# Decoder layer with self-attention, cross-attention, shared and routed experts

A Trainium2 kernel in Tile, and a series of changes to it. Each change is traced through the code, then its result is given.

The kernel holds the residual of 896 tokens as seven SBUF tiles `xs[t]` of 128 rows by 512 columns. Each tile is normalised by `ln_stats`, `ln_rstd` and `ln_apply`, which transposes it on TensorE through a PSUM tile of pool `mm` and copies it into `xn1`. Self-attention then runs over four groups of four heads, with many products formed as seven block products from sums that GpSimd and VectorE prepare; cross-attention, the shared expert and the routed experts follow. Weights and their sums pass through rotating slots of pools such as `weights` and `w_sums`. Tile derives semaphores from reads and writes, and the tags' slot counts bound how far work may run ahead.

## The inputs

The reference program's inputs, by name, type and shape:

~~~text
x: float32 [8, 112, 512]
ctx_2048: float32 [8, 375, 512]
L0_attn_W_K: float32 [16, 128, 512]
L0_attn_W_Q: float32 [16, 128, 512]
L0_attn_W_V: float32 [16, 128, 512]
L0_attn_W_O: float32 [512, 2048]
L0_xattn_Wq: float32 [512, 512]
L0_xattn_Wk: float32 [512, 512]
L0_xattn_Wv: float32 [512, 512]
L0_ffn_gate_w: float32 [8, 512]
L0_ffn_expert_gate: float32 [8, 352, 512]
L0_ffn_expert_up: float32 [8, 352, 512]
L0_ffn_expert_down: float32 [8, 512, 352]
L0_ffn_shared_gate: float32 [704, 512]
L0_ffn_shared_up: float32 [704, 512]
L0_ffn_shared_down: float32 [512, 704]
~~~

## The kernel

This version passes the check below. Parts that the changes do not touch are left out, as marked.

~~~python
from contextlib import ExitStack, nullcontext
import concourse.bass as bass
import concourse.tile as tile
from concourse import mybir
from concourse._compat import with_exitstack
F32 = mybir.dt.float32
I32 = mybir.dt.int32
AF = mybir.ActivationFunctionType
ALU = mybir.AluOpType
AX = mybir.AxisListType
P = 128
B, S, D = 8, 112, 512
NT = B * S
TT = NT // P
SP = P - S
ND = D // P
HALF = NT // 2
H, DH = 16, 128
GH = 4
NG = H // GH
M, MC = 375, 125
NM = M // MC
XH, XD = 32, 16
GW = 32
VW = 32
E, TOPK, FF = 8, 2, 352
FCH = ((0, 128), (128, 128), (256, 96))
SH = 704
SL = 64
NE = NT // SL
NU = (NT * TOPK - E) // SL + E
NS = (NU + 1) // 2
NU = 2 * NS
LN_EPS, RMS_EPS = 1e-5, 1e-6
C_ID = 0
C_MASK = C_ID + P
C_TRI = C_MASK + S
C_EO = C_TRI + E * E
C_UP = C_EO + 2
C_STEP = C_UP + P
C_INC = C_STEP + NE
C_TILE = C_INC + E * E
C_SUM = C_TILE + NU
C_END = C_SUM + E
def seq(ap, b):
    if b:
        return ap[..., (b - 1) * P : (b - 1) * P + S]
    axes = " ".join("abcd"[: len(ap.shape) - 1])
    return ap.rearrange(f"{axes} (t i) -> {axes} t i", t=TT)[..., S:]
def like_seq(ap, b):
    if b:
        return ap
    axes = " ".join("abcd"[: len(ap.shape) - 1])
    return ap.rearrange(f"{axes} (t i) -> {axes} t i", t=TT)
@with_exitstack
def decoder_layer(
    ctx: ExitStack, tc: tile.TileContext, x, ctxT, wqk, wv_all, wo, wx, wgate, wsgu, wsd, wegu, wed_a, wed_b, consts, out
):
    nc = tc.nc
    PSUM = bass.MemoryType.PSUM
    cpool = ctx.enter_context(tc.tile_pool(name="const", bufs=1))
    dpool = ctx.enter_context(tc.tile_pool(name="dram", bufs=1, space=bass.MemoryType.DRAM))
    xpool = ctx.enter_context(tc.tile_pool(name="resid", bufs=1))
    lnpool = ctx.enter_context(tc.tile_pool(name="ln", bufs=2))
    wpool = ctx.enter_context(tc.tile_pool(name="weights", bufs=3))
    mm = ctx.enter_context(tc.tile_pool(name="mm", bufs=4, space=PSUM))
    sc = ctx.enter_context(tc.tile_pool(name="sc", bufs=4, space=PSUM))
    attention = ctx.enter_context(ExitStack())
    xnpool = attention.enter_context(tc.tile_pool(name="normed", bufs=1))
    ctxpool = attention.enter_context(tc.tile_pool(name="ctx", bufs=2))
    cst = cpool.tile([P, C_END], F32, name="cst")
    ident = cst[:, C_ID : C_ID + P]
    mask = cst[:S, C_MASK : C_MASK + S]
    tri = cst[:, C_TRI : C_TRI + E * E]
    eps_ln = cpool.tile([P, 1], F32, name="eps_ln")
    nc.vector.memset(eps_ln, LN_EPS)
    eps_rms = cpool.tile([P, 1], F32, name="eps_rms")
    nc.vector.memset(eps_rms, RMS_EPS)
    xs = []
    for t in range(TT):
        r = xpool.tile([P, D], F32, name=f"x{t}")
        (nc.scalar if t % 2 else nc.sync).dma_start(out=r, in_=x[t * P : (t + 1) * P, :])
        xs.append(r)
    nc.gpsimd.dma_start(out=cst, in_=consts)
    gw = cpool.tile([P, ND, GW], F32, name="gw")
    ones = cpool.tile([P, P], F32, name="ones")
    nc.vector.memset(ones, 1.0)
    zeros = cpool.tile([P, D], F32, name="zeros")
    nc.gpsimd.memset(zeros, 0.0)
    slots = dpool.tile([NS * P, D], F32, name="slots")
    routed = dpool.tile([NS * P, D], F32, name="routed")
    def psum(pool, name):
        return pool.tile([P, 512], F32, tag=pool.name, name=name)
    def load_w(pool, src, name):
        t = pool.tile([P, 4, 512], F32, tag="w", name=name)
        nc.sync.dma_start(out=t, in_=src)
        return t
    def load_ctx(b):
        t = ctxpool.tile([P, ND, M], F32, name=f"ctx{b}", tag="ctx")
        with tc.issue_after(first_weights):
            nc.sync.dma_start(out=t, in_=ctxT[b])
        return t
    def load_shared(i):
        w = load_w(wpool, wsgu[i], f"sw{i}")
        return w.rearrange("p c (i k f) -> p c i k f", i=2, k=2)
    def ln_begin(name):
        return lnpool.tile([P, TT, 2], F32, tag="mv", name=f"mv_{name}")
    def ln_stats(mv, t):
        st = lnpool.tile([P, 6], F32, tag="st", name="st")
        nc.vector.bn_stats(st, xs[t])
        nc.vector.bn_aggr(mv[:, t, :], st)
    def ln_rstd(mv, lo, hi):
        rs = lnpool.tile([P, TT], F32, tag="rs", name="rs")
        nc.scalar.activation(rs[:, lo:hi], mv[:, lo:hi, 1], AF.Sqrt, bias=eps_ln)
        nc.vector.reciprocal(rs[:, lo:hi], rs[:, lo:hi])
        return rs
    def ln_normed(mv, rs, t):
        xn = lnpool.tile([P, D], F32, tag="xn", name="xn")
        nc.vector.tensor_scalar(xn, xs[t], mv[:, t, 0:1], rs[:, t : t + 1], ALU.subtract, ALU.mult)
        return xn
    def ln_apply(mv, rs, t, xnT):
        xn = ln_normed(mv, rs, t)
        pt = psum(mm, "ln_t")
        for c in range(ND):
            nc.tensor.transpose(pt[:, c * P : (c + 1) * P], xn[:, c * P : (c + 1) * P], ident)
        nc.scalar.copy(xnT[:, :, t * P : (t + 1) * P], pt.rearrange("p (c s) -> p c s", c=ND))
    xn1 = xnpool.tile([P, ND, NT], F32, tag="xnT", name="xn1")
    mv1 = ln_begin("1")
    def norm1(lo, hi):
        for t in range(lo, hi):
            ln_stats(mv1, t)
        return [ln_rstd(mv1, lo, hi)] * (hi - lo)
    rs1 = norm1(0, 2) + norm1(2, 4)
    for t in range(4):
        ln_apply(mv1, rs1[t], t, xn1)
    mv2 = ln_begin("2")
    with ExitStack() as sa:
        wvpool = sa.enter_context(tc.tile_pool(name="weights_vo", bufs=2))
        xcp = sa.enter_context(tc.tile_pool(name="x_sums", bufs=1))
        wcp = sa.enter_context(tc.tile_pool(name="w_sums", bufs=3))
        up = sa.enter_context(tc.tile_pool(name="part", bufs=2))
        qkp = sa.enter_context(tc.tile_pool(name="qk", bufs=1))
        vp = sa.enter_context(tc.tile_pool(name="v", bufs=TT))
        v0p = sa.enter_context(tc.tile_pool(name="v0", bufs=2))
        sp = sa.enter_context(tc.tile_pool(name="soft", bufs=3))
        zp = sa.enter_context(tc.tile_pool(name="z", bufs=1))
        def softmax(b, qT, kT, q0):
            ps = psum(sc, "s")
            for h in range(GH):
                nc.tensor.matmul(
                    like_seq(ps[:S, h * S : (h + 1) * S], b),
                    qT[:, h, (b - 1) * P : (b - 1) * P + S] if b else q0[:, h, :],
                    seq(kT[:, h, :], b),
                    start=True,
                    stop=True,
                )
            s = sp.tile([S, GH, S], F32, tag="s", name="s", bufs=5)
            nc.vector.scalar_tensor_tensor(
                out=s,
                in0=ps[:S, : GH * S].rearrange("q (h p) -> q h p", h=GH),
                scalar=float(DH) ** -0.5,
                in1=mask[:, None, :].to_broadcast([S, GH, S]),
                op0=ALU.mult,
                op1=ALU.add,
            )
            mx = sp.tile([S, GH], F32, tag="mx", name="mx")
            nc.vector.tensor_reduce(mx, s, AX.X, ALU.max, negate=True)
            sm = sp.tile([S, GH], F32, tag="sm", name="sm")
            for h in range(GH):
                nc.scalar.activation(s[:, h, :], s[:, h, :], AF.Exp, bias=mx[:, h : h + 1], accum_out=sm[:, h : h + 1])
            return s, sm
        def normalise(s, sm):
            nc.vector.reciprocal(sm, sm)
            nc.gpsimd.tensor_tensor(s, s, sm[:, :, None].to_broadcast([S, GH, S]), ALU.mult)
            return s
        def turn(s):
            pt = psum(sc, "pT")
            for h in range(GH):
                nc.tensor.transpose(pt[:S, h * S : (h + 1) * S], s[:, h, :], ident[:S, :S])
            sT = sp.tile([S, GH, S], F32, tag="sT", name="sT")
            nc.scalar.copy(sT, pt[:S, : GH * S].rearrange("p (h q) -> p h q", h=GH))
            return sT
        def weighted(b, sT, v, zT):
            pz = psum(sc, "z")
            for h in range(GH):
                nc.tensor.matmul(
                    pz[:, h * S : (h + 1) * S],
                    v[:S, h * DH : (h + 1) * DH],
                    sT[:, h, :],
                    start=True,
                    stop=True,
                )
            nc.vector.tensor_copy(
                seq(zT, b), like_seq(pz[:, : GH * S].rearrange("p (h q) -> p h q", h=GH), b)
            )
        xc = xcp.tile([P, 4, 2, HALF], F32, name="xc")
        def token_sums():
            a11, a12 = xn1[:, 0:2, :HALF], xn1[:, 2:4, :HALF]
            a21, a22 = xn1[:, 0:2, HALF:], xn1[:, 2:4, HALF:]
            nc.vector.tensor_tensor(xc[:, 0], a21, a22, ALU.add)
            nc.vector.tensor_tensor(xc[:, 1], xc[:, 0], a11, ALU.subtract)
            nc.vector.tensor_tensor(xc[:, 2], a11, a21, ALU.subtract)
            nc.vector.tensor_tensor(xc[:, 3], a12, xc[:, 1], ALU.subtract)
        ends = xcp.tile([P, ND, P], F32, name="ends")
        def token_ends():
            nc.gpsimd.tensor_copy(
                ends.rearrange("p c (k i) -> p c k i", k=2),
                xn1.rearrange("p c (k i) -> p c k i", k=2)[:, :, :, : P // 2],
            )
        def pair_of_heads(w, h, dst, pool):
            b11, b12 = w[:, h, : D // 2], w[:, h + 1, : D // 2]
            b21, b22 = w[:, h, D // 2 :], w[:, h + 1, D // 2 :]
            t = wcp.tile([P, 4, D // 2], F32, tag="wc", name="wc")
            nc.gpsimd.tensor_tensor(t[:, 0], b12, b11, ALU.subtract)
            nc.gpsimd.tensor_tensor(t[:, 1], b22, t[:, 0], ALU.subtract)
            nc.gpsimd.tensor_tensor(t[:, 2], b22, b12, ALU.subtract)
            nc.gpsimd.tensor_tensor(t[:, 3], b21, t[:, 1], ALU.subtract)
            def product(wt, x):
                ps = psum(pool, "qk")
                for c in range(2):
                    nc.tensor.matmul(
                        ps[:, :HALF], wt[:, c * P : (c + 1) * P], x[:, c, :], start=(c == 0), stop=(c == 1)
                    )
                return ps[:, :HALF]
            def part(name):
                return up.tile([P, HALF], F32, tag=name, name=name)
            lo, hi = dst[:, h : h + 2, :HALF], dst[:, h : h + 2, HALF:]
            p1 = part("p1")
            nc.scalar.copy(p1, product(b11, xn1[:, 0:2, :HALF]))
            u2 = part("u2")
            nc.vector.tensor_tensor(u2, product(t[:, 1], xc[:, 1]), p1, ALU.add)
            p5 = part("p5")
            nc.scalar.copy(p5, product(t[:, 0], xc[:, 0]))
            u3 = part("u3")
            nc.vector.tensor_tensor(u3, product(t[:, 2], xc[:, 2]), u2, ALU.add)
            nc.gpsimd.tensor_tensor(hi[:, 1, :], p5, u3, ALU.add)
            nc.gpsimd.tensor_tensor(p5, p5, u2, ALU.add)
            nc.vector.tensor_tensor(lo[:, 0, :], product(b21, xn1[:, 2:4, :HALF]), p1, ALU.add)
            nc.vector.tensor_tensor(hi[:, 0, :], product(t[:, 3], xn1[:, 2:4, HALF:]), u3, ALU.add)
            nc.vector.tensor_tensor(lo[:, 1, :], product(b22, xc[:, 3]), p5, ALU.add)
        carried = []
        for g in range(NG):
            if g == 0:
                wq, wk = (wpool.tile([P, 4, 512], F32, tag="w", name=f"w{i}_0") for i in range(2))
                for h in range(GH):
                    for i, w in enumerate((wq, wk)):
                        nc.sync.dma_start(out=w[:, h, :], in_=wqk[i, g][:, h, :])
            else:
                wq, wk = (load_w(wpool, wqk[i, g], f"w{i}_{g}") for i in range(2))
            with tc.issue_after(carried[-1]) if g else nullcontext():
                wv = load_w(wvpool, wv_all[g], f"w2_{g}")
            wog = wvpool.tile([P, 4, 512], F32, tag="w", name=f"wo_{g}")
            load = nc.sync.dma_start(out=wog, in_=wo[g])
            if g == 0:
                first_weights = load.ins
                with tc.issue_after(first_weights):
                    nc.sync.dma_start(out=gw, in_=wgate)
                    nc.sync.dma_start(
                        out=slots.rearrange("(j p) d -> p j d", p=P),
                        in_=zeros[:, None, :].to_broadcast([P, NS, D]),
                    )
            qT = qkp.tile([P, GH, NT], F32, tag="qT", name="qT")
            kT = qkp.tile([P, GH, NT], F32, tag="kT", name="kT")
            zT = zp.tile([P, GH, NT], F32, tag="zT", name="zT")
            for h in range(0, GH, 2):
                for w, dst, pool in ((wq, qT, mm), (wk, kT, sc)):
                    if g == 0 and h == 0 and dst is qT:
                        for half in range(2):
                            cols = bass.ds(half * HALF, HALF)
                            for i in range(2):
                                ps = psum(mm, "qk")
                                for c in range(ND):
                                    nc.tensor.matmul(
                                        ps[:, :HALF],
                                        w[:, i, c * P : (c + 1) * P],
                                        xn1[:, c, cols],
                                        start=(c == 0),
                                        stop=(c == ND - 1),
                                    )
                                nc.scalar.copy(dst[:, i, cols], ps[:, :HALF])
                            if half == 0:
                                rs1 = norm1(4, TT)
                                for t in range(4, TT):
                                    ln_apply(mv1, rs1[t - 4], t, xn1)
                                token_sums()
                                token_ends()
                        continue
                    pair_of_heads(w, h, dst, pool)
            soft, turned, vals = {}, {}, {}
            vals[0] = v0p.tile([S, GH * DH], F32, tag="v0", name="v0")
            for t in range(TT):
                vals[t + 1] = vp.tile([P, GH * DH], F32, tag="v", name="v")
            def tail(t):
                nc.sync.dma_start(out=vals[0][t * SP : (t + 1) * SP, :], in_=vals[t + 1][S:, :])
            def values_left():
                ps = psum(mm, "v")
                n = P // 2
                for c in range(ND):
                    nc.tensor.matmul(ps, ends[:, c, :], wv[:, c, :], start=(c == 0), stop=(c == ND - 1))
                nc.scalar.copy(vals[1][:n, :], ps[:n, :])
                nc.scalar.copy(vals[4][n:, :], ps[n:, :])
                tail(3)
            wide = D // 2
            b11, b12 = wv[:, 0:2, :wide], wv[:, 0:2, wide:]
            b21, b22 = wv[:, 2:4, :wide], wv[:, 2:4, wide:]
            wt = [
                w[:, k : k + 2, :]
                for w in (wcp.tile([P, 4, wide], F32, tag="wc", name=f"wvs{i}") for i in range(2))
                for k in (0, 2)
            ]
            nc.gpsimd.tensor_tensor(wt[0], b12, b11, ALU.subtract)
            nc.gpsimd.tensor_tensor(wt[1], b22, wt[0], ALU.subtract)
            nc.gpsimd.tensor_tensor(wt[2], b22, b12, ALU.subtract)
            nc.gpsimd.tensor_tensor(wt[3], b21, wt[1], ALU.subtract)
            def values():
                n = P // 2
                for i in range(3):
                    lo = bass.ds(n + i * P, P)
                    hi = bass.ds(HALF + n + i * P, P)
                    high = vals[5 + i]
                    def product(x, cols, w):
                        ps = psum(mm, "v")
                        for c in range(2):
                            nc.tensor.matmul(ps[:, :wide], x[:, c, cols], w[:, c, :], start=(c == 0), stop=(c == 1))
                        return ps[:, :wide]
                    def part(name):
                        return up.tile([P, HALF], F32, tag=name, name=name)[:, :wide]
                    def low(cols, ps, p):
                        nc.vector.tensor_tensor(p, ps, p, ALU.add)
                        nc.sync.dma_start(out=vals[1 + i][n:, cols], in_=p[:n])
                        nc.sync.dma_start(out=vals[2 + i][:n, cols], in_=p[n:])
                        return nc.sync.dma_start(out=vals[0][i * SP : (i + 1) * SP, cols], in_=p[n - SP : n]).ins
                    p1 = part("p1")
                    nc.scalar.copy(p1, product(xn1[:, 0:2], lo, b11))
                    yield
                    u2 = part("u2")
                    nc.vector.tensor_tensor(u2, product(xc[:, 1], lo, wt[1]), p1, ALU.add)
                    yield
                    p5 = part("p5")
                    nc.scalar.copy(p5, product(xc[:, 0], lo, wt[0]))
                    yield
                    u3 = part("u3")
                    nc.vector.tensor_tensor(u3, product(xc[:, 2], lo, wt[2]), u2, ALU.add)
                    nc.gpsimd.tensor_tensor(high[:, wide:], p5, u3, ALU.add)
                    nc.gpsimd.tensor_tensor(p5, p5, u2, ALU.add)
                    yield
                    low(slice(0, wide), product(xn1[:, 2:4], lo, b21), p1)
                    yield
                    nc.vector.tensor_tensor(high[:, :wide], product(xn1[:, 2:4], hi, wt[3]), u3, ALU.add)
                    yield
                    carry = low(slice(wide, D), product(xc[:, 3], lo, b22), p5)
                    carried.append(carry)
                    tail(4 + i)
                    yield
            def project_o(t):
                ps = psum(mm, "o")
                for h in range(GH):
                    nc.tensor.matmul(
                        ps,
                        zT[:, h, t * P : (t + 1) * P],
                        wog[:, h, :],
                        start=(h == 0),
                        stop=(h == GH - 1),
                    )
                nc.vector.tensor_tensor(xs[t], ps, xs[t], ALU.add)
                if g == NG - 1:
                    ln_stats(mv2, t)
            o11, o12 = wog[:, 0:2, :wide], wog[:, 0:2, wide:]
            o21, o22 = wog[:, 2:4, :wide], wog[:, 2:4, wide:]
            wos = []
            def output_sums():
                for i in range(2):
                    w = wcp.tile([P, 4, wide], F32, tag="wc", name=f"wos{i}")
                    wos.extend((w[:, 0:2, :], w[:, 2:4, :]))
                nc.gpsimd.tensor_tensor(wos[0], o12, o11, ALU.subtract)
                nc.gpsimd.tensor_tensor(wos[1], o22, wos[0], ALU.subtract)
                nc.gpsimd.tensor_tensor(wos[2], o22, o12, ALU.subtract)
                nc.gpsimd.tensor_tensor(wos[3], o21, wos[1], ALU.subtract)
            def project_pair(lo, hi):
                z = [zT[:, :, t * P : (t + 1) * P] for t in (lo, hi)]
                (a11, a12), (a21, a22) = ((t[:, 0:2, :], t[:, 2:4, :]) for t in z)
                room = kT.rearrange("p h n -> p (h n)")[:, lo * 4 * wide : (lo + 1) * 4 * wide]
                s1, s2, s3, s4 = (
                    room[:, k * wide : (k + 1) * wide].rearrange("p (h n) -> p h n", h=2) for k in range(4)
                )
                nc.gpsimd.tensor_tensor(s3, a11, a21, ALU.subtract)
                nc.gpsimd.tensor_tensor(s1, a21, a22, ALU.add)
                nc.gpsimd.tensor_tensor(s2, s1, a11, ALU.subtract)
                nc.gpsimd.tensor_tensor(s4, a12, s2, ALU.subtract)
                def product(x, w):
                    ps = psum(mm, "o")
                    for h in range(2):
                        nc.tensor.matmul(ps[:, :wide], x[:, h, :], w[:, h, :], start=(h == 0), stop=(h == 1))
                    return ps[:, :wide]
                def part(name):
                    return up.tile([P, HALF], F32, tag=name, name=name)[:, :wide]
                add = nc.vector.tensor_tensor if g == NG - 1 else nc.gpsimd.tensor_tensor
                def onto(t, cols, a):
                    add(xs[t][:, cols], xs[t][:, cols], a, ALU.add)
                left, right = slice(0, wide), slice(wide, D)
                p1, w, w4, u3 = part("p1"), part("u2"), part("p5"), part("u3")
                nc.scalar.copy(p1, product(a11, o11))
                nc.vector.tensor_tensor(w, product(a12, o21), p1, ALU.add)
                onto(lo, left, w)
                p4 = product(a22, wos[3])
                nc.vector.tensor_tensor(u3, product(s3, wos[2]), p1, ALU.add)
                p6 = product(s2, wos[1])
                nc.vector.tensor_tensor(u3, p6, u3, ALU.add)
                nc.vector.tensor_tensor(w4, p4, u3, ALU.add)
                onto(hi, left, w4)
                nc.vector.tensor_tensor(p1, p6, p1, ALU.add)
                p5 = product(s1, wos[0])
                nc.vector.tensor_tensor(p1, p5, p1, ALU.add)
                nc.vector.tensor_tensor(u3, p5, u3, ALU.add)
                onto(hi, right, u3)
                nc.vector.tensor_tensor(p1, product(s4, o22), p1, ALU.add)
                onto(lo, right, p1)
                if g == NG - 1:
                    ln_stats(mv2, lo)
                    ln_stats(mv2, hi)
            q0 = vp.tile([P, GH, S], F32, tag="q0", name="q0", bufs=1)
            nc.gpsimd.tensor_copy(like_seq(q0, 0), seq(qT, 0))
# ... lines 423 to 434 left out
            for _ in products:
                pass
            for i, b in enumerate(order):
                new = order[i + ahead] if i + ahead < B else None
                if new is not None:
                    weights = softmax(new, qT, kT, q0)
                if i + 1 < B:
                    turned[order[i + 1]] = turn(soft.pop(order[i + 1]))
                weighted(b, turned.pop(b), vals.pop(b), zT)
                if new is not None:
                    soft[new] = normalise(*weights)
                if i == 0:
# ... lines 447 to 452 left out
    xn2 = xnpool.tile([P, ND, NT], F32, tag="xnT", name="xn2")
    xn3pool = ctx.enter_context(tc.tile_pool(name="normed3", bufs=1, side="right"))
    xn3 = xn3pool.tile([P, ND, NT], F32, name="xn3")
    with ExitStack() as xa:
        kvp = xa.enter_context(tc.tile_pool(name="kv", bufs=2))
        v1p = xa.enter_context(tc.tile_pool(name="v1", bufs=1))
        krp = xa.enter_context(tc.tile_pool(name="kraw", bufs=1))
        qp = xa.enter_context(tc.tile_pool(name="xq", bufs=2))
        qtp = xa.enter_context(tc.tile_pool(name="xqT", bufs=2))
        ep = xa.enter_context(tc.tile_pool(name="exp", bufs=4))
        stp = xa.enter_context(tc.tile_pool(name="sums", bufs=1))
        otp = xa.enter_context(tc.tile_pool(name="oT", bufs=2))
        o0p = xa.enter_context(tc.tile_pool(name="oT0", bufs=1))
        op = xa.enter_context(tc.tile_pool(name="xo", bufs=2))
        wxk, wxv, wxq = (load_w(wpool, wx[i], f"wx{i}") for i in range(3))
        ctxs = {0: load_ctx(0)}
        rawk, rawq, keys, queries, turned = {}, {}, {}, {}, {}
        values = [v1p.tile([MC, NM, XH, VW], F32, name=f"v1_{i}") for i in range(2)]
        for v in values:
            nc.gpsimd.memset(v[:, :, :, XD:], 0.0)
            nc.gpsimd.memset(v[:, :, :, XD : XD + 1], 1.0)
        def head_squares(n, dst, sums):
            sq = krp.tile([P, 512], F32, tag="sq", name="sq", bufs=2)
            i = nc.gpsimd.tensor_tensor(sq[:n], dst, dst, ALU.mult)
            nc.vector.tensor_reduce(sums, sq[:n].rearrange("p (h d) -> p h d", h=XH), AX.X, ALU.add)
            return i.ins
        def rms_scale(t):
            nc.scalar.activation(t, t, AF.Sqrt, bias=eps_rms[: t.shape[0]], scale=1.0 / XD)
            nc.vector.reciprocal(t, t)
        def rms_scale_quick(t):
            nc.scalar.activation(warm, eps_rms[:1], AF.Sqrt)
            nc.vector.tensor_scalar(t, t, 1.0 / XD, RMS_EPS, ALU.mult, ALU.add)
            nc.vector.reciprocal(t, t)
            tc.keep_in_program_order(nc.scalar.activation(t, t, AF.Sqrt))
        def project(b, m, w, name):
            ps = psum(mm, name)
            for c in range(ND):
                nc.tensor.matmul(
                    ps[:MC, :],
                    ctxs[b][:, c, m * MC : (m + 1) * MC],
                    w[:, c, :],
                    start=(c == 0),
                    stop=(c == ND - 1),
                )
            return ps[:MC, :]
        def by_head(t):
            return t.rearrange("p (h d) -> p h d", h=XH)
        def new_keys(b):
            rawk[b] = (
                krp.tile([MC, NM, 512], F32, tag="kraw", name="kraw"),
                krp.tile([MC, NM, XH], F32, tag="kss", name="kss"),
            )
        def key_squares(b, m):
            k, ss = rawk[b]
            head_squares(MC, k[:, m, :], ss[:, m, :])
        def project_k(b, m):
            nc.scalar.copy(rawk[b][0][:, m, :], project(b, m, wxk, "k"))
            key_squares(b, m)
        def project_v(b, m):
            nc.vector.tensor_copy(values[b % 2][:, m, :, :XD], by_head(project(b, m, wxv, "xv")))
        wt = [stp.tile([P, 2, 512], F32, name=f"wt{i}") for i in range(2)]
        wt += [wxq[:, 0:2, :], wxq[:, 2:4, :]]
        def weight_sums(which):
            sums = ((wxv[:, 0:2], wxk[:, 0:2]), (wxv[:, 2:4], wt[0]), (wxv[:, 2:4], wxv[:, 0:2]), (wxk[:, 2:4], wt[1]))
            for i in which:
                nc.gpsimd.tensor_tensor(wt[i], *sums[i], ALU.subtract)
        csum = [stp.tile([P, 2, MC], F32, name=f"csum{i}") for i in range(4)]
        csum.append(stp.tile([P, 2, MC], F32, name="csum4"))
        def halves(b, m):
            return [ctxs[b][:, 2 * k : 2 * k + 2, m * MC : (m + 1) * MC] for k in range(2)]
        def block_sums(a11, a12, a21, a22, dst):
            return (
                nc.gpsimd.tensor_tensor(dst[0], a21, a22, ALU.add),
                nc.gpsimd.tensor_tensor(dst[1], dst[0], a11, ALU.subtract),
                nc.gpsimd.tensor_tensor(dst[2], a11, a21, ALU.subtract),
                nc.gpsimd.tensor_tensor(dst[3], a12, dst[1], ALU.subtract),
            )
        urgent = {}
        def chunk_sums(b):
            sums = block_sums(*halves(b, 0), *halves(b, 1), csum[:4])
            for i in sums if b > 1 else ():
                for other in urgent.values():
                    tc.add_manual_dep(
                        i.ins, other.name, mybir.DependencyInfo(mybir.DependencyClass.Sync, mybir.DependencyReason.DATA)
                    )
        def pair_sums(b):
            block_sums(*halves(b, 2), *halves(b + 1, 2), [csum[0], csum[1], csum[4], csum[2]])
        def product(x, w):
            ps = psum(mm, "kv")
            for c in range(2):
                nc.tensor.matmul(ps[:MC, :], x[:, c, :], w[:, c, :], start=(c == 0), stop=(c == 1))
            return ps[:MC, :]
        def first_chunks(b):
# ... lines 546 to 548 left out
            u = stp.tile([MC, 512], F32, tag="u", name="u")
# ... lines 550 to 568 left out
        def third_chunks(b):
            (a11, a12), (a21, a22) = halves(b, 2), halves(b + 1, 2)
            u = stp.tile([MC, 512], F32, tag="u2", name="u2")
            w = stp.tile([MC, 512], F32, tag="w2", name="w2")
# ... lines 573 to 594 left out
        def steps(n, products):
            for _ in range(n):
                next(products)
# ... lines 598 to 629 left out
        def project_q(t):
            q = qp.tile([P, 512], F32, tag="q", name="q")
            ss = qp.tile([P, XH], F32, tag="qss", name="qss")
# ... lines 633 to 645 left out
        def normed_q(t):
            q, qss = rawq.pop(t)
            rms_scale(qss)
            q3 = q.rearrange("p (h d) -> p h d", h=XH)
            nc.vector.tensor_tensor(q3, q3, qss[:, :, None].to_broadcast([P, XH, XD]), ALU.mult)
            pt = psum(mm, "qT")
            for c in range(ND):
                nc.tensor.transpose(pt[:, c * P : (c + 1) * P], q[:, c * P : (c + 1) * P], ident)
            nc.scalar.copy(xn2[:, :, t * P : (t + 1) * P], pt.rearrange("p (c s) -> p c s", c=ND))
        def spread_q(b):
            queries[b] = qtp.tile([P, ND, 2, S], F32, tag="qT2", name="qT2")
            for e in range(2):
                nc.vector.tensor_scalar(
                    like_seq(queries[b][:, :, e, :], b),
                    seq(xn2, b),
                    cst[:, C_EO + e : C_EO + e + 1],
                    None,
                    ALU.mult,
                )
        def normed_k(b):
            k, kss = rawk.pop(b)
            keys[b] = kvp.tile([P, ND, M], F32, tag="kT2", name="kT2")
# ... lines 668 to 683 left out
        warm = stp.tile([1, 1], F32, name="warm")
        def exp_scores(b, cp, m):
            e = ep.tile([MC, 2, 4, 2, S], F32, tag="e", name="e")
# ... lines 687 to 707 left out
        def weigh(b, cp, es):
# ... lines 709 to 721 left out
            if cp == 0:
                if b == 0:
                    turned[0] = o0p.tile([P, 2, 4, S], F32, name="oT0")
                else:
                    turned[b] = otp.tile([P, 2, 4, P], F32, tag="oT", name="oT")
# ... lines 727 to 732 left out
        def attend(t):
            oT = turned.pop(t + 1)
            for cp in range(2):
# ... lines 736 to 739 left out
                r = op.tile([P, 16, 1], F32, tag="r", name="r")
                nc.vector.reciprocal(r, o[:, :, XD : XD + 1])
                w = op.tile([P, 16, XD], F32, tag="t", name="t")
# ... lines 743 to 771 left out
        def shared_ahead(i, k):
            ps = psum(mm, "gu")
            for c in range(ND):
                nc.tensor.matmul(
                    ps[:, :HALF], sw[0][:, c, i, k, :], xn3[:, c, :HALF], start=(c == 0), stop=(c == ND - 1)
                )
            nc.vector.tensor_copy(ahead[:, 2 * i + k, :HALF], ps[:, :HALF])
        later_rows = ((0, 1), (0, 2), (1, 1), (1, 2))
        pending = None
        for b in range(B):
# ... lines 782 to 796 left out
            if b + 1 < B:
# ... lines 798 to 805 left out
                if b + 2 == B:
                    sw = [load_shared(i) for i in range(2)]
                    ahead = wpool.tile([P, 4, 512], F32, tag="w", name="ahead")
# ... lines 809 to 811 left out
    with ExitStack() as ff:
        ep = ff.enter_context(tc.tile_pool(name="experts", bufs=1))
        shp = ff.enter_context(tc.tile_pool(name="shared", bufs=1))
        gp = ff.enter_context(tc.tile_pool(name="silu", bufs=2))
        rp = ff.enter_context(tc.tile_pool(name="route", bufs=1))
        tp = ff.enter_context(tc.tile_pool(name="slot", bufs=2))
        hidden = shp.tile([P, 6, NT], F32, name="hidden")
        wex = ep.tile([P, E, ND, 2 * FF], F32, name="wex")
        def shared_chunk(i, half, w):
# ... lines 821 to 829 left out
            g = gp.tile([P, HALF], F32, tag="g", name="g")
# ... lines 831 to 844 left out
        part = rp.tile([P, NT], F32, name="part")
        def route():
# ... lines 847 to 863 left out
            red = rp.tile([P, TT], F32, name="red")
            p = rp.tile([P, TT, E], F32, name="prob")
            lg = ps[:, : TT * E].rearrange("p (b e) -> p b e", b=TT)
            full = [P, TT, E, E]
            def per_token(t):
                return t[:, :, None].to_broadcast([P, TT, E])
# ... lines 870 to 872 left out
            tot = rp.tile([P, TT], F32, name="tot")
# ... lines 874 to 878 left out
            above = rp.tile(full, F32, name="above")
            equal = rp.tile(full, F32, name="equal")
# ... lines 881 to 885 left out
            rank = rp.tile([P, TT, E], F32, name="rank")
            nc.vector.tensor_reduce(rank, above, AX.X, ALU.add)
            chosen = rp.tile([P, TT, E], F32, name="chosen")
# ... lines 889 to 894 left out
            run = rp.tile([P, TT + 1, E], F32, name="run")
# ... lines 896 to 898 left out
            steps = rp.tile([P, E, NE], F32, name="steps")
# ... lines 900 to 905 left out
            units = rp.tile([P, E], F32, name="units")
            nc.vector.tensor_reduce(units, steps, AX.X, ALU.add)
            sums = rp.tile([P, E, E], F32, name="sums")
# ... lines 909 to 914 left out
            ends = rp.tile([P, E], F32, name="ends")
            nc.vector.tensor_reduce(ends, sums, AX.X, ALU.add)
            first = rp.tile([P, E], F32, name="first")
            nc.vector.tensor_tensor(first, ends, units, ALU.subtract)
            slot = rp.tile([P, TT, E], F32, name="slot")
# ... lines 920 to 925 left out
            at = rp.tile([P, TOPK, TT], I32, name="at")
            share = rp.tile([P, TOPK, TT], F32, name="share")
            for k in range(TOPK):
                mine = rp.tile([P, TT, E], F32, name=f"mine{k}")
# ... lines 930 to 934 left out
            past = rp.tile([1, NU, E], F32, name="past")
# ... lines 936 to 941 left out
            of = rp.tile([1, NU], F32, name="of")
            nc.vector.tensor_reduce(of, past, AX.X, ALU.add)
            expert = rp.tile([1, NU], I32, name="expert")
            nc.vector.tensor_scalar(expert, of, float(E - 1), None, ALU.min)
            for k in range(TOPK):
                mine = rp.tile([P, TT, E], F32, name=f"prob{k}")
# ... lines 948 to 956 left out
        def normed_row(t):
            pool, tag = ((tp, "xt"), (tp, "y"), (lnpool, "xn"))[t // 2 % 3]
            r = pool.tile([P, D], F32, tag=tag, name=f"row{t}")
            nc.gpsimd.tensor_scalar(
                r, xs[t], mv3[:, t, 0:1], rs3s[t][:, t : t + 1], ALU.subtract, ALU.mult
            )
            rows.append(r)
# ... lines 964 to 979 left out
        def second(j, c):
            return stand[(j * ND + c) % len(stand)]
        def copy_second(j, chunks):
            if j not in moved:
                moved[j] = nc.vector.value_load(expert[:1, 2 * j + 1 : 2 * j + 2], min_val=0, max_val=E - 1)
            for c in chunks:
                nc.vector.tensor_copy(
                    second(j, c), wex[:, bass.ds(moved[j], 1), c, :].rearrange("p o f -> p (o f)")
                )
        def rows_of(j):
            xt = tp.tile([P, D], F32, tag="xt", name="xt")
            (nc.sync if j < 2 else nc.scalar).dma_start(out=xt, in_=slots[j * P : (j + 1) * P, :])
            return xt
        def turned_rows(j):
            xt = loaded.pop(j)
            pt = psum(mm, "xt_t")
            for c in range(ND):
                nc.tensor.transpose(pt[:, c * P : (c + 1) * P], xt[:, c * P : (c + 1) * P], ident)
            xT = tp.tile([P, ND, P], F32, tag="xT", name="xT")
            nc.scalar.copy(xT, pt.rearrange("p (c s) -> p c s", c=ND))
            if j + 2 < NS:
                loaded[j + 2] = rows_of(j + 2)
            return xT
# ... lines 1003 to 1022 left out
        def gate_up(j, e, xT, gu, chunks):
            for c in chunks:
                for k in range(2):
                    cols = slice(k * FF, (k + 1) * FF)
                    for n, w in (
                        (halves[0], wex[:, bass.ds(e, 1), c, cols].rearrange("p o f -> p (o f)")),
                        (halves[1], second(j, c)[:, cols]),
                    ):
                        nc.tensor.matmul(gu[k][n, :FF], xT[:, c, n], w, start=(c == 0), stop=(c == ND - 1))
        def gated(gu):
            g = tp.tile([P, FF], F32, tag="sg", name="sg")
            nc.scalar.activation(g, gu[0][:, :FF], AF.Silu)
            h = tp.tile([P, FF], F32, tag="sh", name="sh")
            nc.vector.tensor_tensor(h, g, gu[1][:, :FF], ALU.mult)
            return h
        def turn_hidden(h):
            pt = psum(mm, "h_t")
            hT = tp.tile([P, 3, P], F32, tag="hT", name="hT")
            for i, (f0, fn) in enumerate(FCH):
                nc.tensor.transpose(pt[:fn, i * P : (i + 1) * P], h[:, f0 : f0 + fn], ident)
            nc.vector.tensor_copy(hT[:, :2, :], pt[:, : 2 * P].rearrange("p (c s) -> p c s", c=2))
            nc.vector.tensor_copy(hT[: FCH[2][1], 2, :], pt[: FCH[2][1], 2 * P : 3 * P])
            return hT
        def down(j, hT, wd):
            ps = psum(mm, "y")
            for i, (_, fn) in enumerate(FCH):
                for n, w in zip(halves, wd):
                    nc.tensor.matmul(
                        ps[n, :], hT[:fn, i, n], w[i][:fn], start=(i == 0), stop=(i == len(FCH) - 1)
                    )
            y = tp.tile([P, D], F32, tag="y", name="y")
            nc.scalar.copy(y, ps)
            nc.sync.dma_start(out=routed[j * P : (j + 1) * P, :], in_=y)
        def add_routed(t, at, share):
            for k in range(TOPK):
                r = tp.tile([P, D], F32, tag=("xt", "y")[k], name=f"got{k}")
                nc.gpsimd.indirect_dma_start(
                    out=r,
                    out_offset=None,
                    in_=routed,
                    in_offset=bass.IndirectOffsetOnAxis(ap=at[:, k, t : t + 1], axis=0),
                )
                nc.vector.scalar_tensor_tensor(xs[t], r, share[:, k, t : t + 1], xs[t], ALU.mult, ALU.add)
# ... lines 1066 to 1083 left out
        for i in range(2):
            g = gp.tile([P, HALF], F32, tag="g", name="g")
# ... lines 1086 to 1096 left out
        thirds = [wpool.tile([P, 4, 512], F32, tag="w", name=f"wd{i}") for i in range(3)]
# ... lines 1098 to 1150 left out
def kernel(**inputs):
# ... lines 1152 to 1155 left out
    def rows_first(w):
        w = np.swapaxes(w, -1, -2)
        w = w.reshape(*w.shape[:-2], -1, P, w.shape[-1])
        return np.swapaxes(w, -3, -2)
# ... lines 1160 to 1188 left out
    args = [
        nc.dram_tensor(k, v.shape, mybir.dt.from_np(v.dtype), kind="ExternalInput").ap()
        for k, v in arrays.items()
    ]
    out = nc.dram_tensor("out_x", (NT, D), F32, kind="ExternalOutput").ap()
# ... lines 1194 to 1199 left out
~~~

## The check

Each version is built for the chip and then run in the instruction-level simulator with its race detector on. The run must end, and the outputs must be finite and agree with the reference within bounds. A version can fail by a data race (a PSUM bank conflict among them), a semaphore race, a deadlock, NaN or inf, wrong values, a read of memory that it has not written, or a refusal by the build. The simulator fills memory that was never written with NaN and refuses most reads of bytes that still belong to an earlier tile. Tile gives a tile its slot at its first write; tiles of one tag take their slots in the order in which the code first writes them, while other ready work may be reordered; a deadlock over slots is found when the kernel is built.

## Change 1, to the kernel above

~~~diff
--- before.py
+++ after.py
@@ -77,9 +77,13 @@
     eps_rms = cpool.tile([P, 1], F32, name="eps_rms")
     nc.vector.memset(eps_rms, RMS_EPS)
     xs = []
+    EARLY = 4
     for t in range(TT):
         r = xpool.tile([P, D], F32, name=f"x{t}")
-        (nc.scalar if t % 2 else nc.sync).dma_start(out=r, in_=x[t * P : (t + 1) * P, :])
+        if t < EARLY:
+            for i, q in enumerate((nc.sync, nc.scalar)):
+                rows = bass.ds(i * (P // 2), P // 2)
+                q.dma_start(out=r[rows, :], in_=x[bass.ds(t * P + i * (P // 2), P // 2), :])
         xs.append(r)
     nc.gpsimd.dma_start(out=cst, in_=consts)
     gw = cpool.tile([P, ND, GW], F32, name="gw")
@@ -107,16 +111,23 @@
         return lnpool.tile([P, TT, 2], F32, tag="mv", name=f"mv_{name}")
     def ln_stats(mv, t):
         st = lnpool.tile([P, 6], F32, tag="st", name="st")
-        nc.vector.bn_stats(st, xs[t])
+        i = nc.vector.bn_stats(st, xs[t])
         nc.vector.bn_aggr(mv[:, t, :], st)
+        return i
+    def ln_root(mv, lo, hi):
+        rs = lnpool.tile([P, TT], F32, tag="rs", name="rs", bufs=4)
+        nc.scalar.activation(rs[:, lo:hi], mv[:, lo:hi, 1], AF.Sqrt, bias=eps_ln)
+        return rs
+    def ln_inverse(rs, lo, hi):
+        return nc.vector.reciprocal(rs[:, lo:hi], rs[:, lo:hi])
     def ln_rstd(mv, lo, hi):
-        rs = lnpool.tile([P, TT], F32, tag="rs", name="rs")
-        nc.scalar.activation(rs[:, lo:hi], mv[:, lo:hi, 1], AF.Sqrt, bias=eps_ln)
-        nc.vector.reciprocal(rs[:, lo:hi], rs[:, lo:hi])
+        rs = ln_root(mv, lo, hi)
+        ln_inverse(rs, lo, hi)
         return rs
     def ln_normed(mv, rs, t):
         xn = lnpool.tile([P, D], F32, tag="xn", name="xn")
-        nc.vector.tensor_scalar(xn, xs[t], mv[:, t, 0:1], rs[:, t : t + 1], ALU.subtract, ALU.mult)
+        i = nc.vector.tensor_scalar(xn, xs[t], mv[:, t, 0:1], rs[:, t : t + 1], ALU.subtract, ALU.mult)
+        ln_normed.last = i.ins
         return xn
     def ln_apply(mv, rs, t, xnT):
         xn = ln_normed(mv, rs, t)
@@ -126,13 +137,18 @@
         nc.scalar.copy(xnT[:, :, t * P : (t + 1) * P], pt.rearrange("p (c s) -> p c s", c=ND))
     xn1 = xnpool.tile([P, ND, NT], F32, tag="xnT", name="xn1")
     mv1 = ln_begin("1")
-    def norm1(lo, hi):
-        for t in range(lo, hi):
-            ln_stats(mv1, t)
-        return [ln_rstd(mv1, lo, hi)] * (hi - lo)
-    rs1 = norm1(0, 2) + norm1(2, 4)
-    for t in range(4):
-        ln_apply(mv1, rs1[t], t, xn1)
+    ps = psum(sc, "idle")
+    for _ in range(18):
+        nc.tensor.matmul(ps[:, :P], ones, ones, start=True, stop=True)
+    def norm_pair(t):
+        ln_stats(mv1, t)
+        roots = [ln_root(mv1, t, t + 1)]
+        tc.keep_in_program_order(ln_stats(mv1, t + 1))
+        roots.append(ln_root(mv1, t + 1, t + 2))
+        for i in range(2):
+            tc.keep_in_program_order(ln_inverse(roots[i], t + i, t + i + 1))
+            ln_apply(mv1, roots[i], t + i, xn1)
+        return tc.issue_after(ln_normed.last)
     mv2 = ln_begin("2")
     with ExitStack() as sa:
         wvpool = sa.enter_context(tc.tile_pool(name="weights_vo", bufs=2))
@@ -242,9 +258,12 @@
         for g in range(NG):
             if g == 0:
                 wq, wk = (wpool.tile([P, 4, 512], F32, tag="w", name=f"w{i}_0") for i in range(2))
-                for h in range(GH):
-                    for i, w in enumerate((wq, wk)):
-                        nc.sync.dma_start(out=w[:, h, :], in_=wqk[i, g][:, h, :])
+                for i, h in ((0, 0), (0, 1), (None, 0), (1, 0), (1, 1), (0, 2), (0, 3), (1, 2), (1, 3)):
+                    if i is None:
+                        for t in range(EARLY, TT):
+                            nc.sync.dma_start(out=xs[t], in_=x[t * P : (t + 1) * P, :])
+                        continue
+                    nc.sync.dma_start(out=(wq, wk)[i][:, h, :], in_=wqk[i, g][:, h, :])
             else:
                 wq, wk = (load_w(wpool, wqk[i, g], f"w{i}_{g}") for i in range(2))
             with tc.issue_after(carried[-1]) if g else nullcontext():
@@ -265,25 +284,34 @@
             for h in range(0, GH, 2):
                 for w, dst, pool in ((wq, qT, mm), (wk, kT, sc)):
                     if g == 0 and h == 0 and dst is qT:
-                        for half in range(2):
-                            cols = bass.ds(half * HALF, HALF)
+                        ps = [psum(mm, "qk") for _ in range(2)]
+                        def queries(lo, n, first):
                             for i in range(2):
-                                ps = psum(mm, "qk")
                                 for c in range(ND):
                                     nc.tensor.matmul(
-                                        ps[:, :HALF],
+                                        ps[i][:, lo - first : lo - first + n],
                                         w[:, i, c * P : (c + 1) * P],
-                                        xn1[:, c, cols],
+                                        xn1[:, c, lo : lo + n],
                                         start=(c == 0),
                                         stop=(c == ND - 1),
                                     )
-                                nc.scalar.copy(dst[:, i, cols], ps[:, :HALF])
-                            if half == 0:
-                                rs1 = norm1(4, TT)
-                                for t in range(4, TT):
-                                    ln_apply(mv1, rs1[t - 4], t, xn1)
-                                token_sums()
-                                token_ends()
+                                if lo + n - first == HALF:
+                                    nc.scalar.copy(dst[:, i, first : first + HALF], ps[i][:, :HALF])
+                        behind = norm_pair(0)
+                        with behind:
+                            queries(0, 2 * P, 0)
+                            behind = norm_pair(2)
+                        queries(2 * P, HALF - 2 * P, 0)
+                        with behind:
+                            for t in range(4, TT):
+                                ln_stats(mv1, t)
+                        rs = ln_rstd(mv1, 4, TT)
+                        for t in range(4, TT):
+                            ln_apply(mv1, rs, t, xn1)
+                        token_sums()
+                        token_ends()
+                        ps = [psum(mm, "qk") for _ in range(2)]
+                        queries(HALF, HALF, HALF)
                         continue
                     pair_of_heads(w, h, dst, pool)
             soft, turned, vals = {}, {}, {}
~~~

The change splits and defers the `xs` loads, normalises the first four tiles through `norm_pair` with pinned vector instructions, and computes the first `qT` heads piecewise in `queries`. Two things are to be checked: whether pinning the `bn_stats` that `ln_stats` returns, after its `bn_aggr` is traced, leaves an order the scheduler can meet, and whether the column pieces accumulated in each `ps[i]` keep their sums.

`tc.keep_in_program_order(ln_stats(mv1, t + 1))` evaluates its argument first. By then `ln_stats` has traced `bn_stats` on `xs[1]` and also `bn_aggr(mv[:, t, :], st)`, and it returns the former. The pin is set with `bn_aggr` already on VectorE's list, so it holds `bn_stats` behind it. `bn_aggr` reads the `st` that `bn_stats` writes, so it must come after. Neither can go first.

Tile 1's root, reciprocal and transposes never run, and its columns of `xn1` stay unwritten. Three `pair_of_heads` calls of group 0 fill their `wc` tiles from weights alone, but their products need `xn1`. They keep all 3 slots of `w_sums`, and `wvs0` is the fourth tile. In `weights`, `w0_0` and `w1_0` await the same products, `w0_1` holds the third slot, and `w1_1` gets none.

The pieces in `ps[i]` cover columns 0 to 255 and 256 to 447, each a finished group of four matmuls. `start` at the second clears status bits and no data, as the Trainium skill's "PSUM — Partial Sum Buffer" states, so the sums would hold. The build deadlocks regardless.

Verdict: it deadlocks.

Result: the version deadlocked.

~~~text
DeadlockException: Deadlock detected!
Tile wvs0_436 (needed by I-438, InstTensorTensor from kernel.py::339) is waiting for a slot of tag 'wc' of pool 'w_sums' (bufs=3); all of that tag's slots are held by wc_311, wc_350, wc_389.
Tile w1_1_947 (needed by I-948, InstDMACopy from kernel.py::100) is waiting for a slot of tag 'w' of pool 'weights' (bufs=3); all of that tag's slots are held by w0_0_160, w0_1_945, w1_0_161.
Tile ctx2_3390 (needed by I-3391, InstDMACopy from kernel.py::105) is waiting for a slot of tag 'ctx' of pool 'ctx' (bufs=2); all of that tag's slots are held by ctx0_3069, ctx1_3361.
If the tiles on a line above must be live at the same time, raise bufs= for their tag or give some of them another tag.
  line 1222, in kernel: with tile.TileContext(nc) as tc:
~~~

## Change 2, to the kernel above

~~~diff
--- before.py
+++ after.py
@@ -77,9 +77,13 @@
     eps_rms = cpool.tile([P, 1], F32, name="eps_rms")
     nc.vector.memset(eps_rms, RMS_EPS)
     xs = []
+    EARLY = 4
     for t in range(TT):
         r = xpool.tile([P, D], F32, name=f"x{t}")
-        (nc.scalar if t % 2 else nc.sync).dma_start(out=r, in_=x[t * P : (t + 1) * P, :])
+        if t < EARLY:
+            for i, q in enumerate((nc.sync, nc.scalar)):
+                rows = bass.ds(i * (P // 2), P // 2)
+                q.dma_start(out=r[rows, :], in_=x[bass.ds(t * P + i * (P // 2), P // 2), :])
         xs.append(r)
     nc.gpsimd.dma_start(out=cst, in_=consts)
     gw = cpool.tile([P, ND, GW], F32, name="gw")
@@ -105,18 +109,24 @@
         return w.rearrange("p c (i k f) -> p c i k f", i=2, k=2)
     def ln_begin(name):
         return lnpool.tile([P, TT, 2], F32, tag="mv", name=f"mv_{name}")
-    def ln_stats(mv, t):
+    def ln_stats(mv, t, pin=lambda i: i):
         st = lnpool.tile([P, 6], F32, tag="st", name="st")
-        nc.vector.bn_stats(st, xs[t])
+        pin(nc.vector.bn_stats(st, xs[t]))
         nc.vector.bn_aggr(mv[:, t, :], st)
+    def ln_root(mv, lo, hi):
+        rs = lnpool.tile([P, TT], F32, tag="rs", name="rs", bufs=4)
+        nc.scalar.activation(rs[:, lo:hi], mv[:, lo:hi, 1], AF.Sqrt, bias=eps_ln)
+        return rs
+    def ln_inverse(rs, lo, hi):
+        return nc.vector.reciprocal(rs[:, lo:hi], rs[:, lo:hi])
     def ln_rstd(mv, lo, hi):
-        rs = lnpool.tile([P, TT], F32, tag="rs", name="rs")
-        nc.scalar.activation(rs[:, lo:hi], mv[:, lo:hi, 1], AF.Sqrt, bias=eps_ln)
-        nc.vector.reciprocal(rs[:, lo:hi], rs[:, lo:hi])
+        rs = ln_root(mv, lo, hi)
+        ln_inverse(rs, lo, hi)
         return rs
     def ln_normed(mv, rs, t):
         xn = lnpool.tile([P, D], F32, tag="xn", name="xn")
-        nc.vector.tensor_scalar(xn, xs[t], mv[:, t, 0:1], rs[:, t : t + 1], ALU.subtract, ALU.mult)
+        i = nc.vector.tensor_scalar(xn, xs[t], mv[:, t, 0:1], rs[:, t : t + 1], ALU.subtract, ALU.mult)
+        ln_normed.last = i.ins
         return xn
     def ln_apply(mv, rs, t, xnT):
         xn = ln_normed(mv, rs, t)
@@ -126,13 +136,18 @@
         nc.scalar.copy(xnT[:, :, t * P : (t + 1) * P], pt.rearrange("p (c s) -> p c s", c=ND))
     xn1 = xnpool.tile([P, ND, NT], F32, tag="xnT", name="xn1")
     mv1 = ln_begin("1")
-    def norm1(lo, hi):
-        for t in range(lo, hi):
-            ln_stats(mv1, t)
-        return [ln_rstd(mv1, lo, hi)] * (hi - lo)
-    rs1 = norm1(0, 2) + norm1(2, 4)
-    for t in range(4):
-        ln_apply(mv1, rs1[t], t, xn1)
+    ps = psum(sc, "idle")
+    for _ in range(18):
+        nc.tensor.matmul(ps[:, :P], ones, ones, start=True, stop=True)
+    def norm_pair(t):
+        ln_stats(mv1, t)
+        roots = [ln_root(mv1, t, t + 1)]
+        ln_stats(mv1, t + 1, tc.keep_in_program_order)
+        roots.append(ln_root(mv1, t + 1, t + 2))
+        for i in range(2):
+            tc.keep_in_program_order(ln_inverse(roots[i], t + i, t + i + 1))
+            ln_apply(mv1, roots[i], t + i, xn1)
+        return tc.issue_after(ln_normed.last)
     mv2 = ln_begin("2")
     with ExitStack() as sa:
         wvpool = sa.enter_context(tc.tile_pool(name="weights_vo", bufs=2))
@@ -265,25 +280,34 @@
             for h in range(0, GH, 2):
                 for w, dst, pool in ((wq, qT, mm), (wk, kT, sc)):
                     if g == 0 and h == 0 and dst is qT:
-                        for half in range(2):
-                            cols = bass.ds(half * HALF, HALF)
+                        def queries(lo, n, first):
                             for i in range(2):
-                                ps = psum(mm, "qk")
                                 for c in range(ND):
                                     nc.tensor.matmul(
-                                        ps[:, :HALF],
+                                        ps[i][:, lo - first : lo - first + n],
                                         w[:, i, c * P : (c + 1) * P],
-                                        xn1[:, c, cols],
+                                        xn1[:, c, lo : lo + n],
                                         start=(c == 0),
                                         stop=(c == ND - 1),
                                     )
-                                nc.scalar.copy(dst[:, i, cols], ps[:, :HALF])
-                            if half == 0:
-                                rs1 = norm1(4, TT)
-                                for t in range(4, TT):
-                                    ln_apply(mv1, rs1[t - 4], t, xn1)
-                                token_sums()
-                                token_ends()
+                                if lo + n - first == HALF:
+                                    nc.scalar.copy(dst[:, i, first : first + HALF], ps[i][:, :HALF])
+                        behind = norm_pair(0)
+                        ps = [psum(mm, "qk") for _ in range(2)]
+                        with behind:
+                            queries(0, 2 * P, 0)
+                            behind = norm_pair(2)
+                        queries(2 * P, HALF - 2 * P, 0)
+                        with behind:
+                            for t in range(4, TT):
+                                ln_stats(mv1, t)
+                        rs = ln_rstd(mv1, 4, TT)
+                        for t in range(4, TT):
+                            ln_apply(mv1, rs, t, xn1)
+                        token_sums()
+                        token_ends()
+                        ps = [psum(mm, "qk") for _ in range(2)]
+                        queries(HALF, HALF, HALF)
                         continue
                     pair_of_heads(w, h, dst, pool)
             soft, turned, vals = {}, {}, {}
~~~

The change splits the early `xs` loads over two queues, normalises the first tiles through `norm_pair` with a `pin` argument to `ln_stats`, and computes the first `qT` heads piecewise in `queries`. Two things are to be checked: whether `xs[EARLY]` to `xs[TT - 1]` are written before `ln_stats` reads them, and whether each `bn_stats` pinned by `keep_in_program_order` has an order consistent with its `bn_aggr`.

`EARLY` is 4 and `TT` is 7. The half-tile DMAs stand under `if t < EARLY:` and fill tiles 0 to 3, rows 0 to 63 on `nc.sync` and rows 64 to 127 on `nc.scalar`. In the `g == 0` branch the loop `for h in range(GH):` still loads only `wq` and `wk`. The code from the creation of `xs` to the deferred statistics is printed in full, and none of it writes `xs[4]` to `xs[6]`.

`norm_pair(0)` and `norm_pair(2)` read tiles 0 to 3. Then `with behind:` runs `ln_stats(mv1, t)` for `t` = 4, 5, 6. The `st` tiles share one tag and are first written in code order, so the `bn_stats` on `xs[4]` comes first and reads 512 unwritten floats per partition.

`pin(nc.vector.bn_stats(st, xs[t]))` applies the pin when `bn_stats` has just been traced and `bn_aggr` has not. The pinned order and the dependency through `st` agree, so the schedule can be built. The run then stops at the read of `xs[4]`; on a chip the statistics of three tiles would come from leftover bytes.

Verdict: it reads memory that it has not written, or goes out of bounds.

Result: the version read memory that it had not written, or went out of bounds.

~~~text
RuntimeError: Attempt to read data for sbuf tensor x4_98 (id: 13) accessed memory that's uninitialized
~~~

## Change 3, to the kernel above

~~~diff
--- before.py
+++ after.py
@@ -77,9 +77,13 @@
     eps_rms = cpool.tile([P, 1], F32, name="eps_rms")
     nc.vector.memset(eps_rms, RMS_EPS)
     xs = []
+    EARLY = 4
     for t in range(TT):
         r = xpool.tile([P, D], F32, name=f"x{t}")
-        (nc.scalar if t % 2 else nc.sync).dma_start(out=r, in_=x[t * P : (t + 1) * P, :])
+        if t < EARLY:
+            for i, q in enumerate((nc.sync, nc.scalar)):
+                rows = bass.ds(i * (P // 2), P // 2)
+                q.dma_start(out=r[rows, :], in_=x[bass.ds(t * P + i * (P // 2), P // 2), :])
         xs.append(r)
     nc.gpsimd.dma_start(out=cst, in_=consts)
     gw = cpool.tile([P, ND, GW], F32, name="gw")
@@ -105,18 +109,24 @@
         return w.rearrange("p c (i k f) -> p c i k f", i=2, k=2)
     def ln_begin(name):
         return lnpool.tile([P, TT, 2], F32, tag="mv", name=f"mv_{name}")
-    def ln_stats(mv, t):
+    def ln_stats(mv, t, pin=lambda i: i):
         st = lnpool.tile([P, 6], F32, tag="st", name="st")
-        nc.vector.bn_stats(st, xs[t])
+        pin(nc.vector.bn_stats(st, xs[t]))
         nc.vector.bn_aggr(mv[:, t, :], st)
+    def ln_root(mv, lo, hi):
+        rs = lnpool.tile([P, TT], F32, tag="rs", name="rs", bufs=4)
+        nc.scalar.activation(rs[:, lo:hi], mv[:, lo:hi, 1], AF.Sqrt, bias=eps_ln)
+        return rs
+    def ln_inverse(rs, lo, hi):
+        return nc.vector.reciprocal(rs[:, lo:hi], rs[:, lo:hi])
     def ln_rstd(mv, lo, hi):
-        rs = lnpool.tile([P, TT], F32, tag="rs", name="rs")
-        nc.scalar.activation(rs[:, lo:hi], mv[:, lo:hi, 1], AF.Sqrt, bias=eps_ln)
-        nc.vector.reciprocal(rs[:, lo:hi], rs[:, lo:hi])
+        rs = ln_root(mv, lo, hi)
+        ln_inverse(rs, lo, hi)
         return rs
     def ln_normed(mv, rs, t):
         xn = lnpool.tile([P, D], F32, tag="xn", name="xn")
-        nc.vector.tensor_scalar(xn, xs[t], mv[:, t, 0:1], rs[:, t : t + 1], ALU.subtract, ALU.mult)
+        i = nc.vector.tensor_scalar(xn, xs[t], mv[:, t, 0:1], rs[:, t : t + 1], ALU.subtract, ALU.mult)
+        ln_normed.last = i.ins
         return xn
     def ln_apply(mv, rs, t, xnT):
         xn = ln_normed(mv, rs, t)
@@ -126,13 +136,18 @@
         nc.scalar.copy(xnT[:, :, t * P : (t + 1) * P], pt.rearrange("p (c s) -> p c s", c=ND))
     xn1 = xnpool.tile([P, ND, NT], F32, tag="xnT", name="xn1")
     mv1 = ln_begin("1")
-    def norm1(lo, hi):
-        for t in range(lo, hi):
-            ln_stats(mv1, t)
-        return [ln_rstd(mv1, lo, hi)] * (hi - lo)
-    rs1 = norm1(0, 2) + norm1(2, 4)
-    for t in range(4):
-        ln_apply(mv1, rs1[t], t, xn1)
+    ps = psum(sc, "idle")
+    for _ in range(18):
+        nc.tensor.matmul(ps[:, :P], ones, ones, start=True, stop=True)
+    def norm_pair(t):
+        ln_stats(mv1, t)
+        roots = [ln_root(mv1, t, t + 1)]
+        ln_stats(mv1, t + 1, tc.keep_in_program_order)
+        roots.append(ln_root(mv1, t + 1, t + 2))
+        for i in range(2):
+            tc.keep_in_program_order(ln_inverse(roots[i], t + i, t + i + 1))
+            ln_apply(mv1, roots[i], t + i, xn1)
+        return tc.issue_after(ln_normed.last)
     mv2 = ln_begin("2")
     with ExitStack() as sa:
         wvpool = sa.enter_context(tc.tile_pool(name="weights_vo", bufs=2))
@@ -242,9 +257,12 @@
         for g in range(NG):
             if g == 0:
                 wq, wk = (wpool.tile([P, 4, 512], F32, tag="w", name=f"w{i}_0") for i in range(2))
-                for h in range(GH):
-                    for i, w in enumerate((wq, wk)):
-                        nc.sync.dma_start(out=w[:, h, :], in_=wqk[i, g][:, h, :])
+                for i, h in ((0, 0), (0, 1), (None, 0), (1, 0), (1, 1), (0, 2), (0, 3), (1, 2), (1, 3)):
+                    if i is None:
+                        for t in range(EARLY, TT):
+                            nc.sync.dma_start(out=xs[t], in_=x[t * P : (t + 1) * P, :])
+                        continue
+                    nc.sync.dma_start(out=(wq, wk)[i][:, h, :], in_=wqk[i, g][:, h, :])
             else:
                 wq, wk = (load_w(wpool, wqk[i, g], f"w{i}_{g}") for i in range(2))
             with tc.issue_after(carried[-1]) if g else nullcontext():
@@ -265,25 +283,34 @@
             for h in range(0, GH, 2):
                 for w, dst, pool in ((wq, qT, mm), (wk, kT, sc)):
                     if g == 0 and h == 0 and dst is qT:
-                        for half in range(2):
-                            cols = bass.ds(half * HALF, HALF)
+                        def queries(lo, n, first):
                             for i in range(2):
-                                ps = psum(mm, "qk")
                                 for c in range(ND):
                                     nc.tensor.matmul(
-                                        ps[:, :HALF],
+                                        ps[i][:, lo - first : lo - first + n],
                                         w[:, i, c * P : (c + 1) * P],
-                                        xn1[:, c, cols],
+                                        xn1[:, c, lo : lo + n],
                                         start=(c == 0),
                                         stop=(c == ND - 1),
                                     )
-                                nc.scalar.copy(dst[:, i, cols], ps[:, :HALF])
-                            if half == 0:
-                                rs1 = norm1(4, TT)
-                                for t in range(4, TT):
-                                    ln_apply(mv1, rs1[t - 4], t, xn1)
-                                token_sums()
-                                token_ends()
+                                if lo + n - first == HALF:
+                                    nc.scalar.copy(dst[:, i, first : first + HALF], ps[i][:, :HALF])
+                        behind = norm_pair(0)
+                        ps = [psum(mm, "qk") for _ in range(2)]
+                        with behind:
+                            queries(0, 2 * P, 0)
+                            behind = norm_pair(2)
+                        queries(2 * P, HALF - 2 * P, 0)
+                        with behind:
+                            for t in range(4, TT):
+                                ln_stats(mv1, t)
+                        rs = ln_rstd(mv1, 4, TT)
+                        for t in range(4, TT):
+                            ln_apply(mv1, rs, t, xn1)
+                        token_sums()
+                        token_ends()
+                        ps = [psum(mm, "qk") for _ in range(2)]
+                        queries(HALF, HALF, HALF)
                         continue
                     pair_of_heads(w, h, dst, pool)
             soft, turned, vals = {}, {}, {}
~~~

The change splits the early `xs` loads, issues the later ones among the `wq` and `wk` loads, pins `bn_stats` through `ln_stats`' `pin` argument, and computes the first `qT` heads piecewise. Two things are to be checked: whether every `xs[t]` is written before `ln_stats` reads it, and whether the pinned order, the `behind` edges and the `mm` slots held by `ps` can all be met together.

Tiles 0 to 3 get rows 0 to 63 and 64 to 127 from two DMAs in the first loop. The list in the `g == 0` branch has nine entries. Eight name each of `wq` and `wk` with `h` = 0 to 3 once, and `(None, 0)` loads `xs[4]`, `xs[5]` and `xs[6]` whole on `nc.sync`. That entry is traced before `ln_stats(mv1, t)` for `t` from 4, so Tile makes each `bn_stats` wait for its DMA.

`pin` receives a `bn_stats` that was just traced, with its `bn_aggr` still to come, and the pinned reciprocals are likewise the newest VectorE instruction. The `behind` edges lead back to `ln_normed` of tiles 1 and 3. Every edge therefore points to earlier traced work, and no cycle arises.

First writes in `mm` run `ln_t` 0, `ln_t` 1, `ps[0]`, `ps[1]`, which fill four slots. `ln_t` 2 and 3 take the first two slots after their `nc.scalar.copy`. The second piece reads `xn1` columns 256 to 447, from tiles 2 and 3, and needs no further slot. Its `start` clears status bits and no data, and nothing writes columns 0 to 255 of `ps[i]` again, so their sums stay. Its copies then free `ps[0]` and `ps[1]`.

Verdict: it passes the check.

Result: the version passed the check.

## Change 4, on top of change 3

~~~diff
--- before.py
+++ after.py
@@ -133,7 +133,8 @@
         pt = psum(mm, "ln_t")
         for c in range(ND):
             nc.tensor.transpose(pt[:, c * P : (c + 1) * P], xn[:, c * P : (c + 1) * P], ident)
-        nc.scalar.copy(xnT[:, :, t * P : (t + 1) * P], pt.rearrange("p (c s) -> p c s", c=ND))
+        i = nc.scalar.copy(xnT[:, :, t * P : (t + 1) * P], pt.rearrange("p (c s) -> p c s", c=ND))
+        ln_apply.last = i.ins
     xn1 = xnpool.tile([P, ND, NT], F32, tag="xnT", name="xn1")
     mv1 = ln_begin("1")
     ps = psum(sc, "idle")
@@ -286,7 +287,7 @@
                         def queries(lo, n, first):
                             for i in range(2):
                                 for c in range(ND):
-                                    nc.tensor.matmul(
+                                    mul = nc.tensor.matmul(
                                         ps[i][:, lo - first : lo - first + n],
                                         w[:, i, c * P : (c + 1) * P],
                                         xn1[:, c, lo : lo + n],
@@ -295,18 +296,20 @@
                                     )
                                 if lo + n - first == HALF:
                                     nc.scalar.copy(dst[:, i, first : first + HALF], ps[i][:, :HALF])
+                            return tc.issue_after(mul.ins)
                         behind = norm_pair(0)
                         ps = [psum(mm, "qk") for _ in range(2)]
                         with behind:
                             queries(0, 2 * P, 0)
                             behind = norm_pair(2)
-                        queries(2 * P, HALF - 2 * P, 0)
-                        with behind:
+                        copied = tc.issue_after(ln_apply.last)
+                        later = queries(2 * P, HALF - 2 * P, 0)
+                        with behind, copied, later:
                             for t in range(4, TT):
                                 ln_stats(mv1, t)
-                        rs = ln_rstd(mv1, 4, TT)
-                        for t in range(4, TT):
-                            ln_apply(mv1, rs, t, xn1)
+                            rs = ln_rstd(mv1, 4, TT)
+                            for t in range(4, TT):
+                                ln_apply(mv1, rs, t, xn1)
                         token_sums()
                         token_ends()
                         ps = [psum(mm, "qk") for _ in range(2)]
~~~

The change queues the statistics, `ln_rstd` and `ln_apply` of the tiles from 4 on behind recorded vector, scalar and tensor instructions, using `behind`, `copied` and `later`. Two things are to be checked: whether these three sets of edges, with the `mm` slots that `ps` and `ln_t` need, form no cycle, and whether `ln_apply.last` and `mul.ins` name the intended instructions when `issue_after` is called.

`behind` names the last `ln_normed` of tile 3 on VectorE. `copied` names tile 3's `nc.scalar.copy` on ScalarE. `later` names a matmul on TensorE. `tc.issue_after` adds edges only from instructions of the same engine traced inside the block, so the statistics, the root and copies, and the transposes of tiles 4 to 6 each queue behind one earlier instruction. The named matmul needs `wq`, `ps` and `xn1` from tiles 2 and 3, and nothing of tiles 4 to 6.

In `mm`, when that matmul has run, `ln_t` 2 and 3 have been copied out, because its columns 256 to 447 come from both tiles and its group follows the copies of both. Two of the four slots are free for `ln_t` 4 and 5. The copies of `ps[0]` and `ps[1]` lie outside the block and free the other two. No edge closes a cycle.

`ln_apply.last` is read after `norm_pair(2)`, whose last call has `t` = 3. `mul` leaves `queries` as the matmul with `i` = 1 and `c` = 3 of columns 256 to 447. The contexts that the other two `queries` calls return are never entered, so they add no edge.

Verdict: it passes the check.

Result: the version passed the check.
